# Graph neural network layers over 6250 nodes and 206250 edges

A Trainium2 kernel in raw Bass, and a series of changes to it. Each change is traced through the code, then its result is given.

Edges are ranked by node block into 1664 tiles of 128, which every pass walks as 52 rounds of four slots with eight tiles each. Per slot of the first four passes, the scalar engine stages indices in idx_ring, the Pool queue gathers table rows into ring, the vector engine builds one-hot matrices, and the tensor engine multiplies them into seven PSUM banks that hold 49 node blocks, with an eighth bank as spare. Between passes, dense turns node features chunk by chunk, multiplies them by weights and leaves the results in y and r. The final edge pass runs a small two-layer network per tile and sums its messages by node. Counting semaphores such as group_used, idx_staged, gathered, hot_ready and dense_out order the engines, and group_used carries SLOTS extra credits so that four slots can be in flight.

## The inputs

The reference program's inputs, by name, type and shape:

~~~text
x: float32 [6250, 64]
src: int32 [206250]
dst: int32 [206250]
edge_weight: float32 [206250]
L0_gnn_W1_rel: float32 [64, 64]
L0_gnn_W1_root: float32 [64, 64]
L0_gnn_b1: float32 [64]
L0_gnn_W2_rel: float32 [64, 64]
L0_gnn_W2_root: float32 [64, 64]
L0_gnn_b2: float32 [64]
L1_gnn_Qw0: float32 [64, 64]
L1_gnn_Qb0: float32 [64]
L1_gnn_Ww0: float32 [64, 128]
L1_gnn_Wb0: float32 [64]
L1_gnn_Qw1: float32 [64, 64]
L1_gnn_Qb1: float32 [64]
L1_gnn_Ww1: float32 [64, 128]
L1_gnn_Wb1: float32 [64]
L2_gnn_W1: float32 [64, 64]
L2_gnn_b1: float32 [64]
L2_gnn_W2: float32 [64, 64]
L2_gnn_b2: float32 [64]
L3_gnn_W1: float32 [128, 64]
L3_gnn_b1: float32 [64]
L3_gnn_W2: float32 [64, 64]
L3_gnn_b2: float32 [64]
~~~

## The kernel

This version passes the check below. Parts that the changes do not touch are left out, as marked.

~~~python
import numpy as np
import concourse.bass as bass
from concourse import mybir
from concourse.alu_op_type import AluOpType as ALU
F32, I32, BF16 = mybir.dt.float32, mybir.dt.int32, mybir.dt.bfloat16
ACT = mybir.ActivationFunctionType
AX = mybir.AxisListType
PE_ENGINE, ACT_ENGINE, DVE_ENGINE = (
    mybir.EngineType.PE, mybir.EngineType.Activation, mybir.EngineType.DVE)
P = 128
N_NODES, N_EDGES, D = 6250, 206250, 64
BLOCKS = -(-N_NODES // P)
COLS = -(-N_EDGES // P)
G, SLOTS = 8, 4
ROUND = G * SLOTS
TILES = -(-(COLS + BLOCKS) // ROUND) * ROUND
ROUNDS = TILES // ROUND
GROUPS = TILES // G
G0 = 13
ROUNDS0 = COLS // (G0 * SLOTS)
BK = ROUNDS
TCH = TILES // P
BANK = 512
PER_BANK, ACC = 7, 72
NBANK = BLOCKS // PER_BANK
LAST_PLACE = (NBANK - 1) * BANK + (PER_BANK - 1) * ACC
ROW = D + 1
PAD_NODE, PAD_LOW = 8191, 200.0
CH = 4
CHUNKS = -(-BLOCKS // CH)
LAYERS = 6
EPS, SLOPE = 1e-5, 0.01
assert COLS == G0 * SLOTS * ROUNDS0 and NBANK * PER_BANK == BLOCKS and TCH * P == TILES
assert BK >= BLOCKS and P * BLOCKS <= PAD_NODE < P * 64
MATS = ["c1_rel", "c1_root", "c2_rel", "c2_root", "q0", "wa0", "wb0", "q1", "wa1", "wb1",
        "bi1", "bi2", "e1a", "e1b", "e2"]
ROWS = ["c1", "c2", "w0", "w1", "bi1", "bi2", "e1"]
class Steps:
    def __init__(self, engine, sem):
        self.engine, self.sem, self.n = engine, sem, 0
    def __call__(self, instruction):
        instruction.then_inc(self.sem, 1)
        self.n = self.n + 1
        self.engine.wait_ge(self.sem, self.n)
    def loop(self, count, each, body):
        first = self.n
        with self.engine.Fori(0, count) as i:
            self.n = first + i * each
            body(i)
        self.n = first + count * each
def build(nc, x_in, src_in, dst_in, w_in, mats_in, rows_in, qb_in, e2b_in, out):
    from contextlib import ExitStack
    ctx = ExitStack()
    with ctx:
        def sb(name, shape, dt=F32):
            return ctx.enter_context(nc.sbuf_tensor(name, shape, dt))
        def sem(name):
            return ctx.enter_context(nc.semaphore(name))
        table = nc.dram_tensor("table", [P * BLOCKS, D], F32, kind="Internal").ap()
        slots_d = nc.dram_tensor("slots_d", [P * TILES, 3], F32, kind="Internal").ap()
        rows_d = nc.dram_tensor("rows_d", [P * TILES, ROW], F32, kind="Internal").ap()
        low_d = nc.dram_tensor("low_d", [TILES, P], F32, kind="Internal").ap()
        place_d = nc.dram_tensor("place_d", [3, TCH, P], I32, kind="Internal").ap()
# ... lines 64 to 123 left out
        acc = ctx.enter_context(nc.psum_tensor("acc", [P, 8 * BANK], F32))
        spare = acc[:, NBANK * BANK:]
        def bank(k):
            return acc[:, k * BANK:(k + 1) * BANK]
        def by_node(t):
            return t.rearrange("p (k n) -> p k n", n=BANK)[:, :, 0:PER_BANK * ACC]\
                .rearrange("p k (j f) -> p k j f", f=ACC)
        sums = by_node(acc[:, 0:NBANK * BANK])
        def nodes(t):
            return t.rearrange("p (k j f) -> p k j f", k=NBANK, j=PER_BANK)
        def mat(name):
            return mats[:, MATS.index(name), :]
        def bias(name, n):
            i = ROWS.index(name)
            return rows[:, i:i + 1, :].to_broadcast([P, n, D])
# ... lines 139 to 164 left out
        GATHER_NO = {CONV1: 0, CONV2: 1, MEAN1: 2, MEAN2: 3, EDGE: 4}
        STAGE_NO = {CONV1: 0, CONV2: 1, MEAN1: 2, MEAN2: 3, TO_SRC: 4, EDGE: 5}
        ROOTS = 4 + 2
        block = ctx.enter_context(nc.Block())
        @block.sync
        def _(sp):
            for to, of in ((src_i, src_in), (dst_i, dst_in), (w_raw, w_in)):
                sp.dma_start(to, of).then_inc(in_edges, 16)
            sp.dma_start(mats[:, :, :], mats_in).then_inc(in_weights, 16)
            sp.dma_start(rows[:, :, :], rows_in.partition_broadcast(P)).then_inc(in_weights, 16)
# ... lines 175 to 188 left out
            def turn_map(n, which):
                sp.wait_ge(map_made, n + 1)
                with nc.allow_non_contiguous_dma(reason="a small table"):
                    for i, m in enumerate(which):
                        sp.dma_start(place_d[m].rearrange("c p -> p c"), map_i[:, m, :])\
                            .then_inc(map_stored, 16)
                    sp.wait_ge(map_stored, 32 if n == 0 else 48)
                for i, m in enumerate(which):
                    sp.dma_start(place[0:1, m, :], place_d[m].rearrange("c p -> (c p)").unsqueeze(0))\
                        .then_inc(map_loaded, 16)
# ... lines 199 to 207 left out
            def store_table(layer):
                sp.wait_ge(dense_out, CHUNKS * (layer + 1))
                sp.dma_start(table.rearrange("(p b) f -> p (b f)", p=P), y).then_inc(table_stored, 16)
# ... lines 211 to 215 left out
            def load_low(edge_pass, n):
                with sp.Fori(0, ROUNDS) as i:
                    for s in range(SLOTS):
                        sp.wait_ge(group_used, edge_pass * GROUPS + i * SLOTS + s + 1)
                        sp.dma_start(lowT[:, s, :],
                                     low_d[bass.ds(i * ROUND + s * G, G), :].rearrange("k e -> (k e)")
                                     .partition_broadcast(P)).then_inc(low_loaded[s], 16)
# ... lines 223 to 226 left out
            for s in range(SLOTS):
                sp.wait_ge(scattered[s], ROUNDS0 * G0 * 16 + ROUNDS * G * 16)
            with sp.Fori(0, ROUNDS) as i:
                for s in range(SLOTS):
                    sp.wait_ge(group_used, BY_SRC * GROUPS + i * SLOTS + s + 1)
                    sp.dma_start(ring[:, s, :, :].rearrange("p g w -> p (g w)"),
                                 wide_rows[:, bass.ds((i * ROUND + s * G) * ROW, G * ROW)])\
# ... lines 234 to 238 left out
            sp.wait_ge(stored, 16)
            sp.wait_ge(rows_cleared, 16 * ROUNDS)
        @block.gpsimd
        def _(pool):
            pool.iota(row_iota[:, :], [[1, P]], base=0, channel_multiplier=0,
                      allow_small_or_imprecise_dtypes=True).then_inc(iotas, 1)
            pool.iota(part_iota[:, :], [[1, 1]], base=0, channel_multiplier=1,
                      allow_small_or_imprecise_dtypes=True).then_inc(iotas, 1)
            pool.iota(block_iota[:, :], [[1, BK]], base=0, channel_multiplier=0,
                      allow_small_or_imprecise_dtypes=True).then_inc(iotas, 1)
            pool.iota(tile_iota[:, :], [[P, TCH]], base=0, channel_multiplier=1,
                      allow_small_or_imprecise_dtypes=True).then_inc(iotas, 1)
            pool.wait_ge(pad_stored, 16)
            with pool.Fori(0, ROUNDS0) as i:
                for s in range(SLOTS):
                    pool.wait_ge(recs_staged, i * SLOTS + s + 1)
                    pool.sem_inc(pool_step, 1)
                    for t in range(G0):
                        pool.indirect_dma_start(
                            slots_d, bass.IndirectOffsetOnAxis(idx_ring[:, s, t:t + 1], 0),
                            rec_ring[:, s, t, :], None, bounds_check=P * TILES - 1, oob_is_err=False
                        ).then_inc(scattered[s], 16)
            def gather(edge_pass, stored_tables):
                pool.wait_ge(table_stored, 16 * stored_tables)
                first = STAGE_NO[edge_pass] * GROUPS
                with pool.Fori(0, ROUNDS) as i:
                    for s in range(SLOTS):
                        pool.wait_ge(idx_staged, first + i * SLOTS + s + 1)
                        pool.sem_inc(pool_step, 1)
                        for t in range(G):
                            pool.indirect_dma_start(
                                ring[:, s, t, 0:D], None, table,
                                bass.IndirectOffsetOnAxis(idx_ring[:, s, t:t + 1], 0)
                            ).then_inc(gathered[s], 16)
            gather(CONV1, 1)
            gather(CONV2, 2)
            gather(MEAN1, 3)
            gather(MEAN2, 4)
            pool.wait_ge(rows_cleared, 16 * ROUNDS)
            first = STAGE_NO[TO_SRC] * GROUPS
            with pool.Fori(0, ROUNDS) as i:
                for s in range(SLOTS):
                    pool.wait_ge(idx_staged, first + i * SLOTS + s + 1)
                    pool.sem_inc(pool_step, 1)
                    for t in range(G):
                        pool.indirect_dma_start(
                            rows_d, bass.IndirectOffsetOnAxis(idx_ring[:, s, t:t + 1], 0),
                            ring[:, s, t, :], None, bounds_check=P * TILES - 1, oob_is_err=False
                        ).then_inc(scattered[s], 16)
            gather(EDGE, 5)
        @block.scalar
        def _(act):
            step = Steps(act, act_step)
            def roots(n):
                act.wait_ge(root_in, n + 1)
                nc.scalar.activation(stat[:, 3, :], stat[:, 2, :], ACT.Sqrt).then_inc(root_out, 1)
            act.wait_ge(recs_made, 1)
            def stage_records(i, waits):
                for s in range(SLOTS):
                    at = i * SLOTS * G0 + s * G0
                    if waits:
                        act.wait_ge(scattered[s], i * (G0 * 16))
                    nc.scalar.copy(idx_ring[:, s, :], pos[:, bass.ds(at, G0)])
                    nc.scalar.copy(rec_ring[:, s, :, :], slots[:, bass.ds(at, G0), :])\
                        .then_inc(recs_staged, 1)
            stage_records(0, False)
            with act.Fori(1, ROUNDS0) as i:
                stage_records(i, True)
            for c in range(TCH):
                act.wait_ge(low_turned, c + 1)
                if c >= 4:
                    act.wait_ge(low_stored[c % SLOTS], 16 * (c // SLOTS))
                nc.scalar.copy(low_turn[:, c % 4, :], bank(c % 4)[:, 0:P]).then_inc(low_copied, 1)
            def dense(layer):
                mid = layer in (2, 3)
                width = 2 * D if layer == 4 else D
                for c in range(CHUNKS + 1):
                    n = layer * CHUNKS + c
                    if c < CHUNKS:
                        cols = min(CH, BLOCKS - CH * c) * P
                        act.wait_ge(turned, n + 1)
                        if n >= 3:
                            act.wait_ge(dense_sums, n - 2)
                        nc.scalar.copy(xT[0:width, n % 3, 0:cols], bank(n % 2)[0:width, 0:cols])\
                            .then_inc(turned_out, 1)
                    if mid and c >= 1:
                        cols = min(CH, BLOCKS - CH * (c - 1)) * P
                        q = (layer - 2) * CHUNKS + c - 1
                        act.wait_ge(q_sums, q + 1)
                        if c >= 3:
                            act.wait_ge(dense_sums, n - 2)
                        nc.scalar.activation(qT[:, q % 2, 0:cols], bank(2 + q % 2)[0:D, 0:cols],
                                             ACT.Identity, bias=qb[:, layer - 2:layer - 1])\
                            .then_inc(q_biased, 1)
            def stage_indices(edge_pass):
                with act.Fori(0, ROUNDS) as i:
                    for s in range(SLOTS):
                        act.wait_ge(group_used, edge_pass * GROUPS + i * SLOTS + s + 1)
                        nc.scalar.copy(idx_ring[:, s, 0:G], gidx[:, bass.ds(i * ROUND + s * G, G)])\
                            .then_inc(idx_staged, 1)
            dense(0)
            stage_indices(CONV1)
            dense(1)
            stage_indices(CONV2)
            roots(0)
            dense(2)
            stage_indices(MEAN1)
            roots(1)
            dense(3)
            stage_indices(MEAN2)
            roots(2)
            roots(3)
            act.wait_ge(root_in, 5)
            nc.scalar.activation(stat[:, 3, :], stat[:, 2, :], ACT.Sqrt).then_inc(root_out, 1)
            dense(4)
            act.wait_ge(pos2_made, 1)
            with act.Fori(0, ROUNDS) as i:
                for s in range(SLOTS):
                    at = i * ROUND + s * G
                    act.wait_ge(group_used, SLOTS + TO_SRC * GROUPS + i * SLOTS + s + 1)
                    act.wait_ge(scattered[s], ROUNDS0 * G0 * 16 + i * (G * 16))
                    nc.scalar.copy(ring[:, s, :, 0:D], bank(s).rearrange("p (g f) -> p g f", g=G))
                    nc.scalar.copy(ring[:, s, :, D:ROW], src_low[:, bass.ds(at, G)].unsqueeze(2))
                    nc.scalar.copy(idx_ring[:, s, 0:G], pos[:, bass.ds(at, G)]).then_inc(idx_staged, 1)
            roots(5)
            dense(5)
            first = EDGE * GROUPS
            with act.Fori(0, ROUNDS) as i:
                for s in range(SLOTS):
                    act.wait_ge(group_used, first + i * SLOTS + s + 1)
                    nc.scalar.copy(idx_ring[:, s, 0:G], gidx[:, bass.ds(i * ROUND + s * G, G)])\
                        .then_inc(idx_staged, 1)
                    at = i * ROUND + s * G
                    _, of = nc.values_load_multi_w_load_instructions(
                        place[0:1, 1, bass.ds(at, G)], engines=(ACT_ENGINE,), min_val=0,
                        max_val=(BLOCKS - 1) * D, skip_runtime_bounds_check_because="counted blocks")
                    def copy_q(t):
                        if t >= 4:
                            act.wait_ge(edge_sums, at + t - 3)
                        nc.scalar.copy(q_now[:, t % 4, :], r[:, bass.ds(of[t], D)]).then_inc(q_copied, 1)
                    for t in range(3):
                        copy_q(t)
                    for t in range(G):
                        if t + 3 < G:
                            copy_q(t + 3)
                        act.wait_ge(edge_sums, at + t + 1)
                        if t >= 2:
                            act.wait_ge(msg_sums, at + t - 1)
                        nc.scalar.activation(hT[0:D, t % 2, :], bank(t % 2)[0:D, 0:P],
                                             ACT.Relu).then_inc(edge_hidden, 1)
            roots(6)
        @block.vector
        def _(dve):
            step = Steps(dve, dve_step)
            v = nc.vector
            dve.sem_inc(tile_added, 2)
            dve.wait_ge(iotas, 4)
            v.memset(zeros[:, :], 0.0).then_inc(consts, 1)
            v.memset(ones[:, :], 1.0).then_inc(consts, 1)
            v.tensor_scalar(ident[:, :], row_iota[:, :], part_iota[:, :], None, ALU.is_equal)\
                .then_inc(consts, 1)
            v.tensor_scalar(before[:, :], row_iota[:, :], part_iota[:, :], None, ALU.is_gt)\
                .then_inc(consts, 1)
            v.memset(hT[D:ROW, :, :], 1.0).then_inc(consts, 1)
            v.memset(msg[:, :, :], 1.0).then_inc(consts, 1)
            step(v.memset(ring[:, :, :, 0:D], 0.0))
            step(v.memset(ring[:, :, :, D:ROW], PAD_LOW))
            v.memset(slots[:, :, 0:1], float(PAD_NODE))
            v.memset(slots[:, :, 1:2], PAD_LOW)
            v.memset(slots[:, :, 2:3], 0.0).then_inc(padded, 1)
            def rank_block(b, cols):
                step(v.tensor_scalar(member[:, 0:cols], blk[:, 0:cols], block_iota[:, bass.ds(b, 1)],
                                     None, ALU.is_equal))
                step(v.tensor_tensor_scan(run[:, 0:cols], member[:, 0:cols], member[:, 0:cols], 0.0,
                                          ALU.add, ALU.max))
                v.tensor_copy(count[:, bass.ds(b, 1)], run[:, cols - 1:cols])
                step(v.copy_predicated(rank[:, 0:cols], member[:, 0:cols].bitcast(I32), run[:, 0:cols]))
            RANK_STEPS = 3
            def add_base(b, cols):
                step(v.tensor_scalar(member[:, 0:cols], blk[:, 0:cols], block_iota[:, bass.ds(b, 1)],
                                     base[:, bass.ds(b, 1)], ALU.is_equal, ALU.mult))
                step(v.tensor_tensor(rank[:, 0:cols], rank[:, 0:cols], member[:, 0:cols], ALU.add))
            BASE_STEPS = 2
            def bases(n):
                v.engine_nop().then_inc(counted, 1)
                dve.wait_ge(base_sums, n + 1)
                step(v.tensor_scalar(total[:, :], spare[:, 64:64 + BK], float(P - 1), None, ALU.add))
                step(v.tensor_copy(total_i[:, :], total[:, :]))
                step(v.tensor_scalar(total_i[:, :], total_i[:, :], 7, None, ALU.arith_shift_right))
                step(v.tensor_copy(total[:, :], total_i[:, :]))
                step(v.tensor_tensor_scan(first_tile[:, :], total[:, :], total[:, :], 0.0, ALU.add, ALU.max))
                step(v.tensor_tensor(first_tile[:, :], first_tile[:, :], total[:, :], ALU.subtract))
                step(v.scalar_tensor_tensor(base[:, :], first_tile[:, :], float(P), spare[:, 0:BK],
                                            ALU.mult, ALU.add))
                step(v.tensor_tensor(
                    started, tile_iota[:, :].unsqueeze(2).to_broadcast([P, TCH, BLOCKS - 1]),
# ... lines 435 to 437 left out
                step(v.tensor_scalar(map_i[:, m, :], map_f[:, :], float(D), None, ALU.mult))
                to = 0 if n == 0 else 2
                step(v.tensor_scalar(total_i[:, 0:TCH], map_f[:, :], 37.0, None, ALU.mult))
                step(v.tensor_scalar(total_i[:, 0:TCH], total_i[:, 0:TCH], 8, None, ALU.arith_shift_right))
                step(v.tensor_copy(total[:, 0:TCH], total_i[:, 0:TCH]))
                step(v.tensor_scalar(total[:, 0:TCH], total[:, 0:TCH], float(BANK - PER_BANK * ACC), None,
                                     ALU.mult))
                v.scalar_tensor_tensor(map_i[:, to, :], map_f[:, :], float(ACC), total[:, 0:TCH],
                                       ALU.mult, ALU.add).then_inc(map_made, 1)
            def slot_numbers(cols):
# ... lines 448 to 473 left out
            v.tensor_copy(slots[:, 0:COLS, 2:3], w_raw.unsqueeze(2)).then_inc(recs_made, 1)
            dve.wait_ge(rows_cleared, 16 * ROUNDS)
            step(v.memset(ring[:, :, :, D:ROW], 1.0))
            dve.wait_ge(slots_loaded, 16)
            v.tensor_copy(low[:, :], slots[:, :, 1]).then_inc(derived, 1)
            v.tensor_copy(weight[:, :], slots[:, :, 2])
            step(v.tensor_copy(pos[:, :], slots[:, :, 0]))
            step(v.tensor_scalar(gidx[:, :], pos[:, :], P - 1, None, ALU.bitwise_and))
            step(v.tensor_copy(src_low[:, :], gidx[:, :]))
            step(v.tensor_scalar(gidx[:, :], pos[:, :], 7, None, ALU.arith_shift_right))
            step(v.tensor_copy(blk[:, :], gidx[:, :]))
            step(v.scalar_tensor_tensor(member[:, :], src_low[:, :], float(BLOCKS), blk[:, :],
                                        ALU.mult, ALU.add))
            v.tensor_scalar(gidx[:, :], member[:, :], float(P * BLOCKS - 1), None, ALU.min)\
                .then_inc(derived, 1)
            step(v.memset(rank[:, :], 0.0))
            def dense(layer):
                mid = layer in (2, 3)
                for c in range(CHUNKS + 1):
                    if mid and c < CHUNKS:
                        cols = min(CH, BLOCKS - CH * c) * P
                        q = (layer - 2) * CHUNKS + c
                        dve.wait_ge(q_biased, q + 1)
                        v.scalar_tensor_tensor(qT[:, q % 2, 0:cols], qT[:, q % 2, 0:cols], SLOPE,
                                               qT[:, q % 2, 0:cols], ALU.mult, ALU.max).then_inc(q_ready, 1)
                    if c >= 1:
                        b0, n = CH * (c - 1), min(CH, BLOCKS - CH * (c - 1))
                        dve.wait_ge(dense_sums, layer * CHUNKS + c)
                        both = bank(4 + (layer * CHUNKS + c - 1) % 2)[:, 0:n * P]\
                            .rearrange("p (b w) -> p b w", b=n)
                        yv = y[:, b0 * D:(b0 + n) * D].rearrange("p (b f) -> p b f", b=n)
                        rv = r[:, b0 * D:(b0 + n) * D].rearrange("p (b f) -> p b f", b=n)
                        if layer == 4:
                            v.tensor_tensor(yv, both[:, :, 0:D],
                                            dinv[:, b0:b0 + n].unsqueeze(2).to_broadcast([P, n, D]), ALU.mult)
                            step(v.tensor_tensor(rv, both[:, :, D:], bias("bi1", n), ALU.add))
                            v.tensor_tensor(rv, rv, bias("bi2", n), ALU.add).then_inc(dense_out, 1)
                        else:
                            v.tensor_copy(yv, both[:, :, 0:D])
                            name = {0: "c1", 1: "c2", 2: "w0", 3: "w1", 5: "e1"}[layer]
                            v.tensor_tensor(rv, both[:, :, D:], bias(name, n), ALU.add)\
                                .then_inc(dense_out, 1)
            def hots(s, at, numbers, weighted):
                ins = v.tensor_tensor(
                    hot[:, s, :, :], row_iota[:, None, :].to_broadcast([P, G, P]),
                    numbers.unsqueeze(2).to_broadcast([P, G, P]), ALU.is_equal)
                if weighted:
                    step(ins)
                    ins = v.tensor_tensor(
                        hot[:, s, :, :], hot[:, s, :, :],
                        weight[:, bass.ds(at, G)].unsqueeze(2).to_broadcast([P, G, P]), ALU.mult)
                return ins
            def convolve(edge_pass, weighted=False, more=None, more_steps=0):
                each = more_steps + (SLOTS if weighted else 0)
                def body(i):
                    for s in range(SLOTS):
                        at = i * ROUND + s * G
                        dve.wait_ge(group_used, edge_pass * GROUPS + i * SLOTS + s + 1)
                        if edge_pass == CONV2:
                            v.tensor_tensor(
                                src_hot[:, s, :, :], row_iota[:, None, :].to_broadcast([P, G, P]),
                                src_low[:, bass.ds(at, G)].unsqueeze(2).to_broadcast([P, G, P]),
                                ALU.is_equal)
                            v.tensor_tensor(
                                src_blk[:, s, :, :],
                                block_iota[:, None, 0:BLOCKS].to_broadcast([P, G, BLOCKS]),
                                blk[:, bass.ds(at, G)].unsqueeze(2).to_broadcast([P, G, BLOCKS]),
                                ALU.is_equal)
                        hots(s, at, low[:, bass.ds(at, G)], weighted).then_inc(hot_ready, 1)
                    if more is not None:
                        more(i)
                step.loop(ROUNDS, each, body)
                dve.wait_ge(group_used, SLOTS + (edge_pass + 1) * GROUPS)
            def relu_sums():
                step(v.tensor_tensor(nodes(h), sums[:, :, :, 0:D], nodes(r[:, :]), ALU.add))
                step(v.tensor_scalar(h, h, 0.0, None, ALU.max))
            def column(t, k):
                return t[:, k, :].rearrange("p (k j) -> p k j", k=NBANK)
            def wide_stat(k):
                return column(stat, k).unsqueeze(3).to_broadcast([P, NBANK, PER_BANK, D])
            def row_sums(of, to):
                step(v.tensor_reduce(column(stat, to), of, AX.X, ALU.add))
            def root(n):
                v.engine_nop().then_inc(root_in, 1)
                dve.wait_ge(root_out, n + 1)
            def layer_norm(n):
                step(v.tensor_tensor(x[:, :], x[:, :], h, ALU.add))
                row_sums(nodes(x[:, :]), 0)
                step(v.tensor_scalar(stat[:, 0, :], stat[:, 0, :], 1.0 / D, None, ALU.mult))
                step(v.tensor_tensor(nodes(x[:, :]), nodes(x[:, :]), wide_stat(0), ALU.subtract))
                step(v.tensor_tensor(h, x[:, :], x[:, :], ALU.mult))
                row_sums(nodes(h), 1)
                step(v.tensor_scalar(stat[:, 2, :], stat[:, 1, :], 1.0 / D, EPS, ALU.mult, ALU.add))
                root(n)
                step(v.reciprocal(stat[:, 0, :], stat[:, 3, :]))
                step(v.tensor_tensor(nodes(x[:, :]), nodes(x[:, :]), wide_stat(0), ALU.mult))
# ... lines 570 to 584 left out
            def ready():
                v.engine_nop().then_inc(nodes_ready, 1)
# ... lines 587 to 623 left out
            def turned_hots(n, i, s):
                dve.wait_ge(low_loaded[s], (n * ROUNDS + i + 1) * 16)
                return v.tensor_scalar(hotT[:, s, :], lowT[:, s, :], part_iota[:, :], None, ALU.is_equal)
            with dve.Fori(0, ROUNDS) as i:
                for s in range(SLOTS):
                    turned_hots(0, i, s).then_inc(hot_ready, 1)
            with dve.Fori(0, ROUNDS) as i:
                for s in range(SLOTS):
                    dve.wait_ge(rows_loaded[s], (i + 1) * 16)
                    dve.wait_ge(group_used, BY_SRC * GROUPS + i * SLOTS + s + 1)
                    hots(s, None, ring[:, s, :, D], False).then_inc(hot_ready, 1)
            dve.wait_ge(group_used, SLOTS + (BY_SRC + 1) * GROUPS)
            db = dinv[:, :].rearrange("p (k j) -> p k j", k=NBANK).unsqueeze(3)\
                .to_broadcast([P, NBANK, PER_BANK, D])
# ... lines 638 to 644 left out
            def edge_hots(i, s):
                dve.wait_ge(group_used, first + i * SLOTS + s + 1)
                turned_hots(1, i, s)
                hots(s, None, low[:, bass.ds(i * ROUND + s * G, G)], False).then_inc(hot_ready, 1)
            def messages(i, s):
                at = i * ROUND + s * G
# ... lines 651 to 653 left out
                for t in range(G + 1):
# ... lines 655 to 658 left out
                    if t >= 1:
# ... lines 660 to 663 left out
                        dve.wait_ge(tile_added, at + t + 2)
            def edge_round(i, last):
                for s in range(SLOTS):
                    if s + 1 < SLOTS:
                        edge_hots(i, s + 1)
                    elif not last:
                        edge_hots(i + 1, 0)
                    messages(i, s)
# ... lines 672 to 682 left out
        def _(pe):
# ... lines 684 to 686 left out
            def base_products(n):
                pe.wait_ge(counted, n + 1)
                mm(spare[:, 0:BK], before[:, :], count[:, :], start=True, stop=True)
                mm(spare[:, 64:64 + BK], ones[:, :], count[:, :], start=True, stop=True)\
                    .then_inc(base_sums, 1)
            base_products(0)
            pe.wait_ge(derived, 1)
            for c in range(TCH):
                if c >= 4:
                    pe.wait_ge(low_copied, c - 3)
                mm(bank(c % 4)[:, 0:P], low[:, c * P:(c + 1) * P], ident[:, :], start=True, stop=True)\
                    .then_inc(low_turned, 1)
            pe.wait_ge(low_copied, TCH)
            pe.wait_ge(in_weights, 16 * 7)
            pe.wait_ge(map_loaded, 32)
            def dense(layer, source):
                mid = layer in (2, 3)
                width = 2 * D if layer == 4 else D
                lag = 2 if mid else 1
                pe.wait_ge(nodes_ready, layer + 1)
                for c in range(CHUNKS + lag):
                    n = layer * CHUNKS + c
                    if c < CHUNKS:
                        if n >= 2:
                            pe.wait_ge(turned_out, n - 1)
                        for t in range(min(CH, BLOCKS - CH * c)):
                            b = CH * c + t
                            last = mm(bank(n % 2)[0:width, t * P:(t + 1) * P],
                                      source[:, b * width:(b + 1) * width], ident[:, :],
                                      start=True, stop=True)
                        last.then_inc(turned, 1)
                    if mid and 1 <= c <= CHUNKS:
                        q = (layer - 2) * CHUNKS + c - 1
                        cols = min(CH, BLOCKS - CH * (c - 1)) * P
                        pe.wait_ge(turned_out, n)
                        if q >= 2:
                            pe.wait_ge(q_biased, q - 1)
                        mm(bank(2 + q % 2)[0:D, 0:cols], mat("q0" if layer == 2 else "q1"),
                           xT[0:D, (n - 1) % 3, 0:cols], start=True, stop=True).then_inc(q_sums, 1)
                    if c >= lag:
                        m = n - lag
                        pe.wait_ge(turned_out, m + 1)
                        if mid:
                            q = (layer - 2) * CHUNKS + c - lag
                            pe.wait_ge(q_ready, q + 1)
                        if m >= 2:
                            pe.wait_ge(dense_out, m - 1)
                        for t in range(min(CH, BLOCKS - CH * (c - lag))):
                            tile = slice(t * P, (t + 1) * P)
                            own = xT[0:D, m % 3, tile]
                            left, right = bank(4 + m % 2)[:, t * P:t * P + D], \
                                bank(4 + m % 2)[:, t * P + D:(t + 1) * P]
                            if layer < 2:
                                a, b = ("c1_rel", "c1_root") if layer == 0 else ("c2_rel", "c2_root")
                                pairs_of = (own, mat(a)), (own, mat(b))
                            elif mid:
                                k = layer - 2
                                pairs_of = (qT[:, q % 2, tile], mat(f"wb{k}")), (own, mat(f"wa{k}"))
                            elif layer == 4:
                                pairs_of = (xT[:, m % 3, tile], bi_stack[:, :]), (own, mat("bi1"))
                            else:
                                pairs_of = (own, edge_w[:, 0, :]), (own, edge_w[:, 1, :])
                            mm(left, *pairs_of[0], start=True, stop=True)
                            last = mm(right, *pairs_of[1], start=True, stop=True)
                        last.then_inc(dense_sums, 1)
                pe.wait_ge(dense_out, (layer + 1) * CHUNKS)
            def clear_sums():
                for k in range(NBANK):
                    mm(bank(k), zeros[:, 0:P], zeros[:, :], start=True, stop=True)
            def blocks_of(which, at):
                _, values = nc.values_load_multi_w_load_instructions(
                    place[0:1, which, bass.ds(at, G)], engines=(PE_ENGINE,), min_val=0,
                    max_val=(BLOCKS - 1) * D if which == 1 else LAST_PLACE,
                    skip_runtime_bounds_check_because="counted blocks")
                return values
            def convolve(edge_pass):
                clear_sums()
                if edge_pass == CONV2:
                    mm(spare[:, 128:128 + BLOCKS], zeros[:, 0:P], zeros[:, 0:BLOCKS], start=True, stop=True)
                columns = ROW if edge_pass in (MEAN1, MEAN2) else D
                with pe.Fori(0, ROUNDS) as i:
                    for s in range(SLOTS):
                        at = i * ROUND + s * G
                        to = blocks_of(2 if edge_pass == BY_SRC else 0, at)
                        pe.wait_ge(hot_ready, edge_pass * GROUPS + i * SLOTS + s + 1)
                        if edge_pass != BY_SRC:
                            pe.wait_ge(gathered[s], (GATHER_NO[edge_pass] * ROUNDS + i + 1) * (G * 16))
                        for t in range(G):
                            if edge_pass == CONV2:
                                mm(spare[:, 128:128 + BLOCKS], src_hot[:, s, t, :], src_blk[:, s, t, :],
                                   start=False, stop=True, skip_group_check=True)
                            last = mm(acc[:, bass.ds(to[t], columns)], hot[:, s, t, :],
                                      ring[:, s, t, 0:columns],
                                      start=False, stop=True, skip_group_check=True)
                        last.then_inc(group_used, 1)
            dense(0, x)
            convolve(CONV1)
            dense(1, h)
            base_products(1)
            pe.wait_ge(map_made, 2)
            convolve(CONV2)
            mm(spare[:, 64:65], zeros[:, 0:P], zeros[:, 0:1], start=True, stop=True).then_inc(deg_summed, 1)
            dense(2, x)
            convolve(MEAN1)
            dense(3, h)
            convolve(MEAN2)
            dense(4, wide)
            with pe.Fori(0, ROUNDS) as i:
                for s in range(SLOTS):
                    of = blocks_of(1, i * ROUND + s * G)
                    pe.wait_ge(hot_ready, TO_SRC * GROUPS + i * SLOTS + s + 1)
                    pe.wait_ge(idx_staged, STAGE_NO[TO_SRC] * GROUPS + i * SLOTS + s + 1 - SLOTS)
                    for t in range(G):
                        last = mm(bank(s)[:, t * D:(t + 1) * D], hotT[:, s, t * P:(t + 1) * P],
                                  y[:, bass.ds(of[t], D)], start=True, stop=True)
                    last.then_inc(group_used, 1)
            pe.wait_ge(idx_staged, (STAGE_NO[TO_SRC] + 1) * GROUPS)
            pe.wait_ge(map_loaded, 48)
            convolve(BY_SRC)
            dense(5, x)
            with pe.Fori(0, ROUNDS) as i:
                for s in range(SLOTS):
                    at = i * ROUND + s * G
                    pe.wait_ge(hot_ready, EDGE * GROUPS + i * SLOTS + s + 1)
                    pe.wait_ge(gathered[s], (GATHER_NO[EDGE] * ROUNDS + i + 1) * (G * 16))
                    for t in range(G + 2):
                        if t < G:
                            pe.wait_ge(q_copied, at + t + 1)
                            if t >= 2:
                                pe.wait_ge(edge_hidden, at + t - 1)
                            z = bank(t % 2)[0:D, 0:P]
                            mm(z, ring[:, s, t, 0:D], ident[:, :], start=True, stop=False)
                            mm(z, q_now[:, t % 4, :], hotT[:, s, t * P:(t + 1) * P], start=False, stop=True)\
                                .then_inc(edge_sums, 1)
                        if 1 <= t <= G:
                            u = t - 1
                            pe.wait_ge(edge_hidden, at + u + 1)
                            if u >= 2:
                                pe.wait_ge(msg_ready, at + u - 1)
                            mm(bank(2 + u % 2)[:, 0:D], hT[:, u % 2, :], e2[:, :],
                               start=True, stop=True).then_inc(msg_sums, 1)
                        if t >= 2:
                            u = t - 2
                            pe.wait_ge(msg_ready, at + u + 1)
                            pe.wait_ge(tile_added, at + u + 1)
                            last = mm(bank(4 + u % 2)[:, 0:ROW], hot[:, s, u, :], msg[:, u % 4, :],
                                      start=True, stop=True)
                            if u < G - 1:
                                last.then_inc(tile_sums, 1)
                    last.then_inc(tile_sums, 1)
                    pe.sem_inc(group_used, 1)
_ORDER = ["x_in", "src_in", "dst_in", "w_in", "mats_in", "rows_in", "qb_in", "e2b_in"]
def kernel(**inputs):
    import concourse.bacc as bacc
    from concourse.bass_utils import run_bass_kernel_spmd
    a = {k: np.asarray(v) for k, v in inputs.items()}
    def edges(v, pad):
        whole = np.full(P * COLS, pad, v.dtype)
        whole[:N_EDGES] = v
        return whole.reshape(P, COLS)
    xs = np.zeros((P * BLOCKS, D), a["x"].dtype)
    xs[:N_NODES] = a["x"]
    ww = [a["L1_gnn_Ww0"], a["L1_gnn_Ww1"]]
    by_name = {
        "c1_rel": a["L0_gnn_W1_rel"], "c1_root": a["L0_gnn_W1_root"],
        "c2_rel": a["L0_gnn_W2_rel"], "c2_root": a["L0_gnn_W2_root"],
        "q0": a["L1_gnn_Qw0"].T, "wa0": ww[0][:, :D].T, "wb0": ww[0][:, D:].T,
        "q1": a["L1_gnn_Qw1"].T, "wa1": ww[1][:, :D].T, "wb1": ww[1][:, D:].T,
        "bi1": a["L2_gnn_W1"].T, "bi2": a["L2_gnn_W2"].T,
        "e1a": a["L3_gnn_W1"][:D], "e1b": a["L3_gnn_W1"][D:], "e2": a["L3_gnn_W2"],
    }
    biases = {"c1": "L0_gnn_b1", "c2": "L0_gnn_b2", "w0": "L1_gnn_Wb0", "w1": "L1_gnn_Wb1",
              "bi1": "L2_gnn_b1", "bi2": "L2_gnn_b2", "e1": "L3_gnn_b1"}
    arrays = {
        "x_in": xs.reshape(BLOCKS, P, D).transpose(1, 0, 2).reshape(P, BLOCKS * D),
        "src_in": edges(a["src"], PAD_NODE), "dst_in": edges(a["dst"], PAD_NODE),
# ... lines 863 to 868 left out
    arrays = {k: np.ascontiguousarray(v) for k, v in arrays.items()}
    nc = bacc.Bacc("TRN2", target_bir_lowering=False, num_devices=1)
    args = [nc.dram_tensor(k, arrays[k].shape, mybir.dt.from_np(arrays[k].dtype), kind="ExternalInput").ap()
            for k in _ORDER]
    out = nc.dram_tensor("out", [P, BLOCKS * D], F32, kind="ExternalOutput").ap()
# ... lines 874 to 877 left out
~~~

## The check

Each version is built for the chip and then run in the instruction-level simulator with its race detector on. The run must end, and the outputs must be finite and agree with the reference within bounds. A version can fail by a data race (a PSUM bank conflict among them), a semaphore race, a deadlock, NaN or inf, wrong values, a read of memory that it has not written, or a refusal by the build. The simulator fills memory that was never written with NaN and refuses most reads of bytes that still belong to an earlier tile.

## Change 1, to the kernel above

~~~diff
--- before.py
+++ after.py
@@ -807,6 +807,7 @@
             with pe.Fori(0, ROUNDS) as i:
                 for s in range(SLOTS):
                     at = i * ROUND + s * G
+                    to = blocks_of(0, at)
                     pe.wait_ge(hot_ready, EDGE * GROUPS + i * SLOTS + s + 1)
                     pe.wait_ge(gathered[s], (GATHER_NO[EDGE] * ROUNDS + i + 1) * (G * 16))
                     for t in range(G + 2):
@@ -814,7 +815,7 @@
                             pe.wait_ge(q_copied, at + t + 1)
                             if t >= 2:
                                 pe.wait_ge(edge_hidden, at + t - 1)
-                            z = bank(t % 2)[0:D, 0:P]
+                            z = spare[0:D, (t % 2) * P:(t % 2 + 1) * P]
                             mm(z, ring[:, s, t, 0:D], ident[:, :], start=True, stop=False)
                             mm(z, q_now[:, t % 4, :], hotT[:, s, t * P:(t + 1) * P], start=False, stop=True)\
                                 .then_inc(edge_sums, 1)
~~~

In the tensor engine's edge loop, the hidden-layer product z moves from bank(t % 2) to one of two P-column halves of spare, and each group also loads place values through blocks_of(0, at). Two things are to be checked: whether the Relu activation into hT reads the PSUM region that z names, and whether the two halves of spare can share one bank while the engines overlap.

The scalar engine's edge pass still contains `nc.scalar.activation(hT[0:D, t % 2, :], bank(t % 2)[0:D, 0:P],`. It waits for `edge_sums` at `at + t + 1`, which the second product into `z` raises, so the moment is right. The address is not: `z` now lies in columns 0:128 or 128:256 of `spare`, bank 7. Columns 0:128 of banks 0 and 1 were last written by `dense(5, x)`: with 13 chunks, n = 76 left block 44 of x in bank 0, and n = 77 left block 48 in bank 1.

The two halves take 512 bytes each of one 2 KiB bank. A `start=True` product clears written bits across that bank in the quadrants it writes but keeps data, as the Trainium skill's PSUM page states, and each tile's two products are issued with no other product between them, so both halves hold complete sums. The activation stays in banks 0 and 1 and does not meet these writes.

The place of failure is therefore the operand. Every tile's `hT` is the Relu of block 44 or block 48, `e2` multiplies that, and finite but wrong messages reach the node sums.

Verdict: it gives wrong values.

Result: the version gave wrong values.

~~~text
output 0 (6250, 64): relative error 2.305e-01 (under 2e-2 is asked for); farthest at (2995, 33): 0.0725497230887413 for -0.8415783643722534
~~~

## Change 2, to the kernel above

~~~diff
--- before.py
+++ after.py
@@ -362,12 +362,15 @@
                     nc.scalar.copy(idx_ring[:, s, 0:G], pos[:, bass.ds(at, G)]).then_inc(idx_staged, 1)
             roots(5)
             dense(5)
-            first = EDGE * GROUPS
-            with act.Fori(0, ROUNDS) as i:
-                for s in range(SLOTS):
-                    act.wait_ge(group_used, first + i * SLOTS + s + 1)
-                    nc.scalar.copy(idx_ring[:, s, 0:G], gidx[:, bass.ds(i * ROUND + s * G, G)])\
-                        .then_inc(idx_staged, 1)
+            AHEAD = SLOTS - 1
+            def edge_indices(n, at):
+                act.wait_ge(group_used, EDGE * GROUPS + n + 1)
+                nc.scalar.copy(idx_ring[:, at % SLOTS, 0:G], gidx[:, bass.ds(n * G, G)])\
+                    .then_inc(idx_staged, 1)
+            def edge_round(i, last):
+                for s in range(SLOTS):
+                    if not last or s + AHEAD < SLOTS:
+                        edge_indices(i * SLOTS + s + AHEAD, s + AHEAD)
                     at = i * ROUND + s * G
                     _, of = nc.values_load_multi_w_load_instructions(
                         place[0:1, 1, bass.ds(at, G)], engines=(ACT_ENGINE,), min_val=0,
@@ -386,6 +389,11 @@
                             act.wait_ge(msg_sums, at + t - 1)
                         nc.scalar.activation(hT[0:D, t % 2, :], bank(t % 2)[0:D, 0:P],
                                              ACT.Relu).then_inc(edge_hidden, 1)
+            for n in range(AHEAD):
+                edge_indices(n, n)
+            with act.Fori(0, ROUNDS - 1) as i:
+                edge_round(i, False)
+            edge_round(ROUNDS - 1, True)
             roots(6)
         @block.vector
         def _(dve):
~~~

The scalar engine's edge pass now stages gather indices AHEAD groups early, through a prologue, a loop of ROUNDS - 1 rounds and a peeled last round. Two things are to be checked: whether each group_used wait in edge_indices can be met by work that does not itself need later scalar instructions, and whether every group is staged once, into an idx_ring slot whose earlier gather has finished.

`convolve` ends on `group_used` at `SLOTS + (edge_pass + 1) * GROUPS`, so the count stands four above the groups finished. `edge_indices(n, ...)` waits for `EDGE * GROUPS + n + 1`, which means n - 3 finished edge groups; n = 0, 1, 2 need none. At group m = 4i + s the call has n = m + 3 and needs groups 0 to m - 1. Of the scalar engine's work, the tensor engine needs for group m - 1 the indices of its gather, `q_copied` and `edge_hidden`. Its indices were staged at group m - 4 or in the prologue, and its eight `copy_q` calls and eight activations precede this wait in the scalar program. No later scalar instruction is needed.

The prologue stages 3 groups, 51 rounds stage 4 each (n = 3 to 206), and the last round stages only s = 0, n = 207: 208 in all, equal to `GROUPS`. Slot `(s + 3) % 4` equals n % 4, the slot the Pool queue reads. Its previous user is group m - 1, which the tensor engine counted only after that slot's `gathered` semaphore had gained all 8 × 16 = 128 increments. The TO_SRC scatters were awaited in full before the BY_SRC rows were loaded, so the prologue's slots are free too.

Verdict: it passes the check.

Result: the version passed the check.

## Change 3, on top of change 2

~~~diff
--- before.py
+++ after.py
@@ -389,11 +389,6 @@
                             act.wait_ge(msg_sums, at + t - 1)
                         nc.scalar.activation(hT[0:D, t % 2, :], bank(t % 2)[0:D, 0:P],
                                              ACT.Relu).then_inc(edge_hidden, 1)
-            for n in range(AHEAD):
-                edge_indices(n, n)
-            with act.Fori(0, ROUNDS - 1) as i:
-                edge_round(i, False)
-            edge_round(ROUNDS - 1, True)
             roots(6)
         @block.vector
         def _(dve):
~~~

The change deletes the scalar engine's prologue over edge_indices, its loop over edge_round and the final edge_round call, leaving both functions defined. Two things are to be checked: whether idx_staged still reaches every count that gather(EDGE, 5) waits for, and whether q_copied and edge_hidden still reach every count that the tensor engine's edge loop waits for.

Each staged pass adds 208 to `idx_staged`, and the five passes numbered 0 to 4 in `STAGE_NO` bring it to 1040. `gather(EDGE, 5)` sets `first` to 5 × 208 = 1040 and waits for 1041 before its first DMA. After `dense(5)` the scalar block now holds only `roots(6)`; `edge_indices` is defined but not called. The Pool queue stops there.

`gathered[0]` therefore stays at 4 × 52 × 128 = 26624, while the tensor engine's first edge group asks for (4 × 52 + 1) × 128 = 26752. Behind that wait lie the products that raise `msg_sums` and `tile_sums`, so the vector engine's first `messages` cannot proceed. The scalar engine sits in `roots(6)`, waiting for the vector engine to bring `root_in` to 7. Scalar waits for vector, vector for tensor, tensor for Pool, and Pool for an increment that no remaining instruction makes. The sync queue's `load_low` fills four slots and then waits for one finished edge group.

A second fault lies in the deleted call: `copy_q` and the activation no longer run, so `q_copied` stays below the 1 awaited at t = 0 and `edge_hidden` below the 1 awaited at t = 1. Both waits stand after the `gathered` wait in the tensor program, so that one is met first.

Verdict: it deadlocks.

Result: the version deadlocked.

~~~text
DeadlockException: Deadlock detected!
simulate(): machine quiescent with 7 timeline(s) still parked — deadlock:
  The program has branches, so an instruction said to be still to come may never run.
  Core 0: PL is stuck at I-1137 (EventSemaphore, just before kernel.py:269): idx_staged (Sem136) is 1040 and must be >= 1041. Everything found on this core that adds to it has run; ACT I-1906 (TensorCopy, kernel.py:362) is the last in program order.
  Core 0: SP is stuck at I-7328 (FusedRegOps, just before kernel.py:220): group_used (Sem138) is 1252 and must be >= 1253. PE I-7007 (EventSemaphore, just after kernel.py:835) would add 1, but comes 60 instructions after I-7705, where PE is stuck; 3 more instructions would add to it.
[cut]
~~~
